# A change to a kernel

A Trainium2 kernel in raw Bass. Each change is traced through the code before it is run; then its result is given, and at the end why.

## The inputs

From the reference program:

~~~python
kernel_name = 'mk_gps_d2_gnn_r8_0c73e1'
~~~

The reference program's inputs, by name, type and shape:

~~~text
x: float32 [6250, 256]
src: int32 [200000]
dst: int32 [200000]
L0_gnn_W: float32 [256, 64]
L0_gnn_b: float32 [64]
L0_gnn_a_src: float32 [4, 64]
L0_gnn_a_dst: float32 [4, 64]
L0_mix_w_qkv: float32 [768, 256, 5]
L0_mix_bn_gamma: float32 [768]
L0_mix_bn_beta: float32 [768]
L0_mix_w_dw: float32 [768, 1, 5]
L0_mix_w_pw: float32 [768, 32, 1]
L0_mix_w_res: float32 [256, 512, 1]
L0_mix_b_res: float32 [256]
L0_ffn_Wg: float32 [256, 8]
L0_ffn_bg: float32 [8]
L0_ffn_bias: float32 [8]
L0_ffn_W1: float32 [8, 256, 512]
L0_ffn_b1: float32 [8, 512]
L0_ffn_W2: float32 [8, 512, 256]
L0_ffn_b2: float32 [8, 256]
L1_gnn_W: float32 [256, 256]
L1_gnn_attn_fc: float32 [4, 128]
L1_gnn_ln_gamma: float32 [256]
L1_gnn_ln_beta: float32 [256]
L1_gnn_ffn_w: float32 [256, 256]
L1_gnn_ffn_b: float32 [256]
L1_mix_Wqkv: float32 [256, 768]
L1_mix_Wproj: float32 [256, 256]
L1_mix_bproj: float32 [256]
L1_mix_ln_g: float32 [256]
L1_mix_ln_b: float32 [256]
L1_mix_Wg1: float32 [256, 64]
L1_mix_bg1: float32 [64]
L1_mix_Wg2: float32 [64, 256]
L1_mix_bg2: float32 [256]
L1_ffn_Wr: float32 [256, 8]
L1_ffn_br: float32 [8]
L1_ffn_W1: float32 [8, 256, 256]
L1_ffn_b1: float32 [8, 256]
L1_ffn_g1: float32 [8, 256]
L1_ffn_be1: float32 [8, 256]
L1_ffn_m1: float32 [8, 256]
L1_ffn_v1: float32 [8, 256]
L1_ffn_W2: float32 [8, 256, 256]
L1_ffn_b2: float32 [8, 256]
L1_ffn_g2: float32 [8, 256]
L1_ffn_be2: float32 [8, 256]
L1_ffn_m2: float32 [8, 256]
L1_ffn_v2: float32 [8, 256]
L1_ffn_Wo: float32 [8, 256, 256]
L1_ffn_bo: float32 [8, 256]
~~~

## The kernel

This version passes the check below. Parts that the changes do not touch are left out, as marked.

~~~python
import itertools
import math
import numpy as np
import concourse.bass as bass
from concourse import mybir
from contextlib import ExitStack, contextmanager
F32 = mybir.dt.float32
BF16 = mybir.dt.bfloat16
I32 = mybir.dt.int32
U32 = mybir.dt.uint32
ALU = mybir.AluOpType
ACT = mybir.ActivationFunctionType
# ... lines 13 to 22 left out
KT = 8
STEP_RING = 4
SPREAD_RING = 2
PAIR_STEPS = -(-EJ // KT)
PAIRS = PAIR_STEPS * KT // 2
SINGLES = NT - 1
STEPS = PAIR_STEPS + SINGLES // KT
ENTRIES = PAIRS + SINGLES
TILES = STEPS * KT
SORTED = -(-EJ // P) * P
assert SINGLES % KT == 0 and PAIR_STEPS % STEP_RING == 0
# ... lines 34 to 46 left out
    def __init__(self, eng, sem, per=0, turn=None):
        self.eng, self.sem, self.n, self.per, self.turn = eng, sem, 0, per, turn
# ... lines 49 to 89 left out
    g.before = sb("before", [P, P])
# ... lines 91 to 134 left out
        def sem(name):
            return own.enter_context(semaphore(nc, name))
# ... lines 137 to 347 left out
def stage_sort(nc, g, x, src, dst, guest):
# ... lines 349 to 365 left out
    with stage(nc) as own:
        def sb(name, shape, dt=F32):
            return own.enter_context(nc.sbuf_tensor(name, shape, dt))
        def sem(name):
            return own.enter_context(semaphore(nc, name))
# ... lines 371 to 409 left out
        with nc.allow_non_contiguous_dma(reason="small columns"), nc.Block() as block:
            @block.sync
            def _(sp):
# ... lines 413 to 419 left out
                for c, (g0, g1) in enumerate(LISTS):
# ... lines 421 to 440 left out
            def _(act):
# ... lines 442 to 449 left out
                for n, (what, k, _) in enumerate(steps):
                    for h in range(2):
                        to = keys[now[h]]
                        for c, (g0, g1) in enumerate(CHUNKS[h]):
# ... lines 454 to 470 left out
                for c, (g0, g1) in enumerate(LISTS):
# ... lines 472 to 474 left out
                for c, (g0, g1) in enumerate(LISTS):
# ... lines 476 to 479 left out
            def _(pe):
                def turn(h, n, of):
                    pe.wait_ge(done[h], n + 1)
                    for c, (g0, g1) in enumerate(CHUNKS[h]):
# ... lines 484 to 488 left out
                for n, (what, k, _) in enumerate(steps):
# ... lines 490 to 521 left out
                for c, (g0, g1) in enumerate(LISTS):
# ... lines 523 to 528 left out
            def _(dve):
# ... lines 530 to 550 left out
                def exchange_both_ways(of, to, lo, hi, k, bit):
                    def part(t, d):
                        v = t[:, lo:hi].rearrange("p (h d m two l) -> p h d m two l", d=2, m=1 << (k - bit - 1), two=2, l=1 << bit)
                        return v[:, :, d, :, 0, :], v[:, :, d, :, 1, :]
                    for d in range(2):
                        (a0, a1), (b0, b1) = part(of, d), part(to, d)
# ... lines 557 to 592 left out
                def list_edges(lo, hi, key, part, down):
                    row, edge = part.bitcast(I32), key.bitcast(I32)
# ... lines 595 to 604 left out
                    link(nc.vector.scalar_tensor_tensor(part, loc, float(1 - P), loc, ALU.add, ALU.mult))
                    link(nc.vector.tensor_scalar(part, part, float(P), own_pad[:, 0:1], ALU.mult, ALU.min))
                    link(nc.vector.tensor_tensor(col, col, part, ALU.max))
# ... lines 608 to 633 left out
                link(nc.vector.tensor_scalar(cum[:, :], ps_a[:, 0:NT], -0.5, 0.5 * P * EJ, ALU.mult, ALU.add))
                dve.sem_inc(ends, 1)
                link(nc.vector.tensor_copy(start_i[:, :], cum[:, 0:SINGLES]))
                link(nc.vector.tensor_single_scalar(start_i[:, :], start_i[:, :], 7, ALU.logical_shift_right))
                nc.vector.tensor_copy(tile_of[:, :], start_i[:, :])
                link(nc.vector.tensor_single_scalar(odd_i[:, :], start_i[:, :], 1, ALU.bitwise_and))
                link(nc.vector.tensor_copy(odd[:, :], odd_i[:, :]))
                link(nc.vector.tensor_tensor(block_of[:, PAIRS:ENTRIES], single_no[:, :], odd[:, :], ALU.add))
                nc.vector.tensor_tensor(tile_hot[:, :, :], tile_of[:, :].unsqueeze(1).to_broadcast([P, GROUPS, SINGLES]),
                                        lane_of[:, :].unsqueeze(2).to_broadcast([P, GROUPS, SINGLES]), ALU.is_equal).then_inc(hot_made, 1)
                real_keys(G4, EJ)
                link(nc.vector.memset(keys[1][:, EJ:SORTED].bitcast(I32), LAST_KEY))
                sign_keys(G4, SORTED)
                runs_of_128(G4, SORTED)
                finish(1)
                for k in range(8, TOP + 1):
                    if k == TOP:
                        ready(0)
                        ready(1)
                        of, to = keys[now[0]], keys[1 - now[0]]
                        (l0, l1), (h0, h1) = SPANS
                        n = h1 - h0
                        nc.vector.tensor_tensor(to[:, l0:l0 + n], of[:, l0:l0 + n], of[:, h0:h1], ALU.min)
                        nc.vector.tensor_tensor(to[:, h0:h1], of[:, l0:l0 + n], of[:, h0:h1], ALU.max)
                        link(nc.vector.tensor_copy(to[:, l0 + n:l1], of[:, l0 + n:l1]))
                        now[0], now[1] = 1 - now[0], 1 - now[1]
                    for h in range(2):
                        if k < TOP:
                            ready(h)
                            merge(h, reversed(range(min(k - 7, 10))))
                        else:
                            merge(h, reversed(range(10)))
                    if k < TOP:
                        for h in range(2):
                            ready(h)
                            merge(h, reversed(range(7)))
                assert now[0] == now[1] and 2 * len(steps) == guest.LAST_SLOT
                link(nc.vector.tensor_scalar(own_pad[:, :], g.lane[:, :], float(NT * P), None, ALU.add))
                of, other = keys[now[0]], keys[1 - now[0]]
                list_edges(0, 2 * PAIRS, of[:, 0:2 * PAIRS], other[:, 0:2 * PAIRS], block_of[:, 0:PAIRS])
                dve.sem_inc(listed, 1)
                guest.moments(dve)
                dve.wait_ge(fetched, 1)
                link(nc.vector.tensor_copy(of[:, 2 * PAIRS:TILES], ps_t[:, 0:SINGLES]))
                list_edges(2 * PAIRS, TILES, of[:, 2 * PAIRS:TILES], other[:, 2 * PAIRS:TILES], None)
                dve.sem_inc(listed, 1)
def stage_aggregate(nc, g, tag, table, width, shared, rows, row_list, acc, top, guest):
    TURNS = -(-STEPS // STEP_RING)
    ENDING = STEPS - (TURNS - 1) * STEP_RING
    VW = width - 4
    PARTS = 3
    TOPPED = not shared
    SC = 12 if TOPPED else 8
    with stage(nc) as own:
        def sb(name, shape, dt=F32):
            return own.enter_context(nc.sbuf_tensor(name + tag, shape, dt))
        def sem(name):
            return own.enter_context(semaphore(nc, name + tag))
        got = sb("got", [P, STEP_RING, KT, width])
        st_idx = sb("st_idx", [P, STEP_RING, KT], I32)
        spread = sb("spread", [P, SPREAD_RING, KT * P], BF16)
        hot = sb("hot", [P, 2, KT, P])
        hot_t = sb("hot_t", [P, 2, KT, P], BF16)
        weighted = sb("weighted", [P, 2, KT, AW])
        z = sb("z", [P, KT, 4])
        z2 = sb("z2", [P, KT, 4])
        row_score = sb("row_score", [P, KT, SC])
        rest = weighted[:, 0, :, :].rearrange("p k c -> p (k c)")[:, 0:NTP * SC].rearrange("p (t c) -> p t c", c=SC)
        split = sb("score_split", [P, NTP, PARTS, SC], BF16)
        ps_s = own.enter_context(nc.psum_tensor("ps_score" + tag, [P, 512], F32))
        ps_g = own.enter_context(nc.psum_tensor("ps_sum" + tag, [P, 2, 512], F32))
        ps_w = own.enter_context(nc.psum_tensor("ps_weight" + tag, [P, 512], F32))
        weights = ps_w[:, 0:KT * 4].rearrange("p (k c) -> p k c", c=4)
        SP = PARTS * SC
        scores = ps_s[:, 0:KT * SP].rearrange("p (k a) -> p k a", a=SP)
        BEHIND = KT * SP
        count_to = ps_s[:, BEHIND:BEHIND + P]
        high, peak = (ps_s[:, BEHIND + P + k * KT * 4:BEHIND + P + (k + 1) * KT * 4].rearrange("p (k c) -> p k c", c=4) for k in range(2))
        idx_staged, hot_ready, hot_t_ready = sem("idx_staged"), sem("hot_ready"), sem("hot_t_ready")
        spread_in = [sem(f"spread_in{r}") for r in range(SPREAD_RING)]
        scored, z_ready, w_ready, scaled = sem("scored"), sem("z_ready"), sem("w_ready"), sem("scaled")
        summed, added, chain, cleared = sem("summed"), sem("added"), sem("z_chain"), sem("acc_cleared")
        parted, parts_made = sem("part_chain"), sem("score_parts")
        gathered = [sem(f"gathered{r}") for r in range(STEP_RING)]
        guest.enter(own)
        block = own.enter_context(nc.Block())
        def blocks_of(pair, count, engine):
            _, values = nc.values_load_multi_w_load_instructions(
                g.pair_block[0:1, ds(pair, count)], engines=(engine,), min_val=0, max_val=NT - 1,
                skip_runtime_bounds_check_because="stage_sort bounds every block number by NT - 1 before it is listed")
            return values
        def later(turn, r, by):
            return turn + (r + by) // STEP_RING, (r + by) % STEP_RING
        def exists(last, r, by):
            return not last or r + by < ENDING
        def steps_of(last):
            return range(ENDING if last else STEP_RING)
        def entries(i):
            return KT // 2 if not isinstance(i, int) or i < PAIR_STEPS else KT
        def first_entry(i):
            if not isinstance(i, int) or i < PAIR_STEPS:
                return i * (KT // 2)
            return PAIRS + (i - PAIR_STEPS) * KT
        def low(i):
            return range(entries(i) // 2)
        def high_of(i):
            return range(entries(i) // 2, entries(i))
        def all_turns(eng, one_turn):
            guest.phase = "first"
            one_turn(0, True, False)
            for lo, hi, guest.phase in guest.spans:
                if hi - lo == 1:
                    one_turn(lo, False, False)
                else:
                    with eng.Fori(lo, hi) as turn:
                        one_turn(turn, False, False)
            guest.phase = "last"
            one_turn(TURNS - 1, False, True)
        @block.gpsimd
        def _(pool):
            def gather(turn, r, first):
                j = turn * STEP_RING + r
# ... lines 756 to 763 stand in the diff
            for r in range(STEP_RING):
                gather(0, r, True)
            with pool.Fori(1, TURNS - 1) as turn:
                for r in range(STEP_RING):
                    gather(turn, r, False)
            for r in steps_of(True):
                gather(TURNS - 1, r, False)
        @block.sync
        def _(sp):
            def load(turn, r, first):
                i = turn * STEP_RING + r
                if not (first and r < SPREAD_RING):
                    sp.wait_ge(hot_t_ready, i - (SPREAD_RING - 1))
                sp.dma_start(spread[:, r % SPREAD_RING, :], row_list[ds(i, 1), :].to_broadcast([P, KT * P])).then_inc(spread_in[r % SPREAD_RING], 16)
            def one_turn(turn, first, last):
                for r in steps_of(last):
                    load(turn, r, first)
                    guest.load(sp, turn, r)
            all_turns(sp, one_turn)
        @block.scalar
        def _(act):
            def stage_idx(turn, r):
                nc.scalar.copy(st_idx[:, r, :], g.col_idx[:, ds((turn * STEP_RING + r) * KT, KT)]).then_inc(idx_staged, 1)
            def weigh(turn, r, first):
                i = turn * STEP_RING + r
                act.wait_ge(z_ready, i + 1)
                nc.scalar.activation(weights, z[:, :, :], ACT.Exp).then_inc(w_ready, 1)
                if not (first and r < 2):
                    act.wait_ge(summed, first_entry(i - 1))
                nc.scalar.activation(weighted[:, r % 2, :, 256:AW], z[:, :, :], ACT.Exp).then_inc(w_ready, 1)
            def one_turn(turn, first, last):
                for r in steps_of(last):
                    if not isinstance(turn, int) or (turn + 1) * STEP_RING + r < STEPS:
                        stage_idx(turn + 1, r)
                    if exists(last, r, 1):
                        t, q = later(turn, r, 1)
                        weigh(t, q, first and r + 1 < STEP_RING)
                    guest.scalar(act, turn, r)
            for r in range(STEP_RING):
                stage_idx(0, r)
            weigh(0, 0, True)
            all_turns(act, one_turn)
        @block.tensor
        def _(pe):
            def score(turn, r, first):
                i = turn * STEP_RING + r
                blocks = blocks_of(first_entry(i), entries(i), mybir.EngineType.PE)
                pe.wait_ge(hot_t_ready, i + 1)
                if not (first and r == 0):
                    pe.wait_ge(z_ready, i)
                for k in range(KT):
                    b = blocks[k * entries(i) // KT]
                    last = nc.tensor.matmul(scores[:, k, :], hot_t[:, r % 2, k, :],
                                            split[:, :, :, :].rearrange("p t a c -> p (t a c)")[:, ds(b * SP, SP)],
                                            start=True, stop=True)
                last.then_inc(scored, 1)
            def sum_up(turn, r, first, half):
                i = turn * STEP_RING + r
                if 0 in half:
                    pe.wait_ge(hot_ready, i + 1)
                    pe.wait_ge(scaled, i + 1)
                for p in half:
                    if not (first and r == 0 and p < 2):
                        pe.wait_ge(added, first_entry(i) + (p - 1))
                    n = KT // entries(i)
                    for k in range(n * p, n * p + n):
                        last = nc.tensor.matmul(ps_g[:, p % 2, 0:AW], hot[:, r % 2, k, :], weighted[:, r % 2, k, :],
                                                start=(k == n * p), stop=(k == n * p + n - 1))
                    last.then_inc(summed, 1)
            def one_turn(turn, first, last):
                for r in steps_of(last):
                    sum_up(turn, r, first, low(turn * STEP_RING + r))
                    if exists(last, r, 2):
                        t, q = later(turn, r, 2)
                        score(t, q, first and r + 2 < STEP_RING)
                    guest.tensor(pe, turn, r)
                    sum_up(turn, r, first, high_of(turn * STEP_RING + r))
            pe.wait_ge(parts_made, 1)
            score(0, 0, True)
            score(0, 1, True)
            all_turns(pe, one_turn)
        @block.vector
        def _(dve):
            def one_hot(turn, r, first):
                i = turn * STEP_RING + r
                if not (first and r == 0):
                    dve.wait_ge(scored, i + 1)
                nc.vector.tensor_tensor(hot[:, r % 2, :, :], count_to.unsqueeze(1).to_broadcast([P, KT, P]),
                                        g.row_loc[:, ds(i * KT, KT)].unsqueeze(2).to_broadcast([P, KT, P]),
                                        ALU.is_equal).then_inc(hot_ready, 1)
            def one_hot_t(turn, r):
                i = turn * STEP_RING + r
                dve.wait_ge(spread_in[r % SPREAD_RING], (turn * (STEP_RING // SPREAD_RING) + r // SPREAD_RING) * 16 + 16)
                nc.vector.tensor_scalar(hot_t[:, r % 2, :, :].rearrange("p k n -> p (k n)"), spread[:, r % SPREAD_RING, :],
                                        g.lane[:, 0:1], None, ALU.is_equal).then_inc(hot_t_ready, 1)
            def exponents(turn, r):
                i = turn * STEP_RING + r
                link = Chain(dve, chain, 5 if TOPPED else 2, i)
                d = got[:, r, :, VW:width]
                dve.wait_ge(gathered[r], turn * (16 * KT) + 16 * KT)
                if isinstance(i, int) and i == 0:
                    dve.wait_ge(scored, 1)
                link(nc.vector.tensor_reduce(row_score[:, :, :], scores.rearrange("p k (a c) -> p k c a", a=PARTS), AX.X, ALU.add))
                if TOPPED:
                    link(nc.vector.tensor_tensor(z2[:, :, :], d, row_score[:, :, 8:12], ALU.add))
                    link(nc.vector.tensor_tensor(peak, z2[:, :, :], peak, ALU.max))
                    nc.vector.tensor_tensor(high, d, row_score[:, :, 0:4], ALU.add).then_inc(chain, 1)
                    nc.vector.scalar_tensor_tensor(z2[:, :, :], d, 0.2, row_score[:, :, 4:8], ALU.mult, ALU.add).then_inc(chain, 1)
                    link.n = 5
                    link.wait()
                else:
                    nc.vector.tensor_tensor(high, d, row_score[:, :, 0:4], ALU.add)
                    link(nc.vector.scalar_tensor_tensor(z2[:, :, :], d, 0.2, row_score[:, :, 4:8], ALU.mult, ALU.add))
                nc.vector.tensor_tensor(z[:, :, :], z2[:, :, :], high, ALU.max).then_inc(z_ready, 1)
                link.end()
            def scale(turn, r):
                i = turn * STEP_RING + r
                dve.wait_ge(w_ready, i * 2 + 2)
                w = weights.unsqueeze(3).to_broadcast([P, KT, 4, 64])
                out = weighted[:, r % 2, :, 0:256].rearrange("p k (h d) -> p k h d", h=4)
                if shared:
                    v = got[:, r, :, 0:64].unsqueeze(2).to_broadcast([P, KT, 4, 64])
                else:
                    v = got[:, r, :, 0:256].rearrange("p k (h d) -> p k h d", h=4)
                nc.vector.tensor_tensor(out, v, w, ALU.mult).then_inc(scaled, 1)
            def add(turn, r, first, half, blocks):
                i = turn * STEP_RING + r
                for p, b in zip(half, blocks):
                    dve.wait_ge(summed, first_entry(i) + (p + 1))
                    if not (first and r == 0 and p == 0):
                        dve.wait_ge(added, first_entry(i) + p)
                    nc.vector.tensor_tensor(acc[:, ds(b * AW, AW)], acc[:, ds(b * AW, AW)], ps_g[:, p % 2, 0:AW],
                                            ALU.add).then_inc(added, 1)
            DVE = mybir.EngineType.DVE
            def one_turn(turn, first, last):
                for r in steps_of(last):
                    i = turn * STEP_RING + r
                    t, q = (turn, r - 1) if r else (turn - 1, STEP_RING - 1)
                    scale(turn, r)
                    if first and r == 0:
                        behind, blocks = 0, blocks_of(first_entry(i), len(low(i)), DVE)
                    else:
                        behind = len(high_of(i - 1))
                        blocks = blocks_of(first_entry(i) - behind, behind + len(low(i)), DVE)
                        add(t, q, first, high_of(i - 1), blocks[:behind])
                    guest.vector_first(dve, turn, r)
                    if exists(last, r, 1):
                        one_hot(*later(turn, r, 1), first and r + 1 < STEP_RING)
                    if exists(last, r, 2):
                        one_hot_t(*later(turn, r, 2))
                    if exists(last, r, 1):
                        exponents(*later(turn, r, 1))
                    add(turn, r, first, low(i), blocks[behind:])
                    guest.vector_then(dve, turn, r)
                if last:
                    half = high_of(STEPS - 1)
                    add(turn, ENDING - 1, False, half, blocks_of(first_entry(STEPS - 1) + half[0], len(half), DVE))
            def score_parts():
                link = Chain(dve, parted)
                of = rows[:, :].rearrange("p (t c) -> p t c", c=8)
                nc.vector.tensor_tensor(rest[:, :, 0:4], of[:, :, 0:4], of[:, :, 4:8], ALU.subtract)
                if TOPPED:
                    nc.vector.tensor_copy(rest[:, :, 8:12], of[:, :, 0:4])
                link(nc.vector.scalar_tensor_tensor(rest[:, :, 4:8], of[:, :, 0:4], 0.2, of[:, :, 4:8], ALU.mult, ALU.subtract))
                for part in range(PARTS):
                    link(nc.vector.tensor_copy(split[:, :, part, :], rest[:, :, :]))
                    if part < PARTS - 1:
                        link(nc.vector.tensor_tensor(rest[:, :, :], rest[:, :, :], split[:, :, part, :], ALU.subtract))
                dve.sem_inc(parts_made, 1)
            nc.vector.tensor_copy(count_to, g.iota_row[:, :]).then_inc(cleared, 1)
            nc.vector.memset(peak, -BIG).then_inc(cleared, 1)
            dve.wait_ge(cleared, 2)
            one_hot(0, 0, True)
            score_parts()
            one_hot_t(0, 0)
            one_hot_t(0, 1)
            nc.vector.memset(acc[:, :], 0.0).then_inc(cleared, 1)
            guest.prepare(dve)
            dve.wait_ge(cleared, 3)
            exponents(0, 0)
            all_turns(dve, one_turn)
            if TOPPED:
                nc.vector.tensor_copy(top[:, :, :], peak)
# ... lines 947 to 959 left out
    _, passes = nc.values_load_multi_w_load_instructions(g.passes[0:1, 0:1], min_val=1, max_val=MOST_PASSES)
# ... lines 961 to 965 left out
def stage_l0_close(nc, g, of, table, mix):
# ... lines 967 to 969 left out
    with stage(nc) as own:
        def sb(name, shape):
            return own.enter_context(nc.sbuf_tensor(name, shape, F32))
        def sem(name):
            return own.enter_context(semaphore(nc, name))
# ... lines 975 to 983 left out
        with nc.Block() as block:
# ... lines 985 to 1024 left out
            def _(dve):
# ... lines 1026 to 1036 left out
                for k in range(2):
                    for part, (at, width, of) in enumerate(((0, 512, ps_x), (512, 256, ps_r))):
                        dve.wait_ge(spread_made, 2 * k + part + 1)
# ... lines 1040 to 1071 left out
        def sem(name):
            return own.enter_context(semaphore(nc, name))
# ... lines 1074 to 1291 left out
        to, of = ((self.w1s[:, e * 2:e * 2 + 2, :], w1[e].rearrange("(c p) n -> p c n", p=P)),
                  (self.w2s[:, e * 4:e * 4 + 4, :], w2[e].rearrange("(c p) n -> p c n", p=P)),
                  (self.b1s[:, e, :], b1[e:e + 1, :].to_broadcast([P, WIDE_E])),
                  (self.b2s[:, e, :], b2[e:e + 1, :].to_broadcast([P, D])))[piece % 4]
        sp.dma_start(to, of).then_inc(self.weights_in, 16)
class TileOrder:
    def __init__(self, groups):
        ends = list(itertools.accumulate(groups))
        self.span = [(e - n, e) for n, e in zip(groups, ends)]
        self.of = [p for p, n in enumerate(groups) for _ in range(n)]
# ... lines 1302 to 1306 left out
    def starts(self, i):
        for p, (a, b) in enumerate(self.span):
# ... lines 1309 to 1311 left out
    def share(self, i, ahead, part):
# ... lines 1313 to 1316 left out
        n = max(1, b - a - 2) if part else b - a
# ... lines 1318 to 1328 left out
def stage_l0_out(nc, g, x, mix, acc, w, biases, comb, xn_rows):
# ... lines 1330 to 1333 left out
    with stage(nc) as own:
        def sb(name, shape, dt=F32):
            return own.enter_context(nc.sbuf_tensor(name + "_m", shape, dt))
        def sem(name):
            return own.enter_context(semaphore(nc, name + "_m"))
# ... lines 1339 to 1353 left out
        with nc.Block() as block:
# ... lines 1355 to 1437 left out
            def _(dve):
                link = Chain(dve, chain)
                def tell(s):
                    t = slice(s * SUP, (s + 1) * SUP)
                    part = a3[:, t, 0:D].rearrange("p t (h d) -> p t h d", h=4)
                    nc.vector.tensor_tensor(part, part, rden[:, t, :].unsqueeze(3).to_broadcast([P, SUP, 4, 64]), ALU.mult).then_inc(told, 1)
# ... lines 1444 to 1498 left out
def stage_route(nc, g, comb, inputs):
    with stage(nc) as own:
        def sb(name, shape, dt=F32):
            return own.enter_context(nc.sbuf_tensor(name, shape, dt))
        def sem(name):
            return own.enter_context(semaphore(nc, name))
# ... lines 1505 to 1538 left out
        with nc.Block() as block:
# ... lines 1540 to 1568 left out
            def _(dve):
# ... lines 1570 to 1617 left out
                for t in range(2 * NT):
# ... lines 1619 to 1622 left out
                    for v, value in enumerate((g.lane[:, 0:1], float(i + NTP * k + 1))):
# ... lines 1624 to 1641 left out
def stage_experts(nc, g, inputs, xn_rows, y_rows):
# ... lines 1643 to 1645 left out
    with stage(nc) as own:
        def sb(name, shape, dt=F32):
            return own.enter_context(nc.sbuf_tensor(name, shape, dt))
        def sem(name):
            return own.enter_context(semaphore(nc, name))
# ... lines 1651 to 1682 left out
        with nc.Block() as block:
            @block.gpsimd
            def _(pool):
                def get(j):
                    if j >= RING:
                        pool.wait_ge(x_turned, j - (RING - 1))
                    pool.nop(nofuse=True)
                    pool.indirect_dma_start(xin[:, j % RING, :], None, xn_rows,
                                            bass.IndirectOffsetOnAxis(ap=g.slot_row[:, j:j + 1], axis=0)).then_inc(loaded[j % RING], 16)
                def put(j):
                    pool.wait_ge(y_kept, j + 1)
                    pool.nop(nofuse=True)
# ... lines 1695 to 1832 left out
        def sem(name):
            return own.enter_context(semaphore(nc, name + "_e"))
# ... lines 1835 to 2109 left out
        def sem(name):
            return own.enter_context(semaphore(nc, name))
# ... lines 2112 to 2139 left out
    def out_tile(self, turn, r, behind=0):
# ... lines 2141 to 2300 left out
def stage_l1_tail(nc, g, acc, top, table, x_t, norm, w_r, b_r, comb, side):
# ... lines 2302 to 2305 left out
    with stage(nc) as own:
        def sb(name, shape, dt=F32):
            return own.enter_context(nc.sbuf_tensor(name + "_t", shape, dt))
        def sem(name):
            return own.enter_context(semaphore(nc, name + "_t"))
# ... lines 2311 to 2336 left out
        with nc.allow_non_contiguous_dma(reason="columns of weights"), nc.Block() as block:
# ... lines 2338 to 2385 left out
            def _(act):
# ... lines 2387 to 2399 left out
                for i in range(order.ticks):
                    if i >= 1 and order.chained(i - 1) is not None:
                        root(0, order.chained(i - 1))
                    for p, (a, b) in enumerate(order.span):
# ... lines 2404 to 2464 left out
            def _(dve):
                link = Chain(dve, chain)
                def tell(p):
                    a, b = order.span[p]
                    part = a3[:, a:b, 0:D].rearrange("p t (h d) -> p t h d", h=4)
                    nc.vector.tensor_tensor(part, part, ex[:, a:b, :].unsqueeze(3).to_broadcast([P, b - a, 4, 64]), ALU.mult).then_inc(told, 1)
# ... lines 2471 to 2511 left out
                for i in range(order.ticks + 1):
# ... lines 2513 to 2539 left out
                    for p, (a, b) in enumerate(order.span):
                        if i == b + 4:
                            factors(1, p)
class FfnInputs:
# ... lines 2544 to 2548 left out
        def sem(name):
            return own.enter_context(semaphore(nc, name))
# ... lines 2551 to 2560 left out
    def first(self, sp):
        self.load(sp, 0, 0)
        with self.nc.allow_non_contiguous_dma(reason="channel columns"):
            for layer, arrays in enumerate(self.bn):
                for k, a in enumerate(arrays):
# ... lines 2566 to 2568 left out
def stage_ffn(nc, g, turned, comb, inputs, out):
# ... lines 2570 to 2573 left out
    with stage(nc) as own:
        def sb(name, shape, dt=F32):
            return own.enter_context(nc.sbuf_tensor(name, shape, dt))
        def sem(name):
            return own.enter_context(semaphore(nc, name))
# ... lines 2579 to 2589 left out
        with nc.Block() as block:
# ... lines 2591 to 2604 left out
            def _(pe):
# ... lines 2606 to 2631 left out
                def expert(pair, par, final=False):
# ... lines 2633 to 2639 left out
                    pe.nop(nofuse=True)
                pe.wait_ge(w_in[0], 96)
                first_layer(0, 0, 0)
                pe.nop(nofuse=True)
# ... lines 2644 to 2649 left out
            def _(act):
# ... lines 2651 to 2654 left out
                def step(pair, par, s, first):
                    q = (pair * 2 + par) * SUPS + s
                    for l, h in enumerate((h1, h2)):
# ... lines 2658 to 2667 left out
                def own_columns(pair, par):
# ... lines 2669 to 2672 left out
                    act.nop(nofuse=True)
# ... lines 2674 to 2718 left out
def build_all(nc, A, out):
# ... lines 2720 to 2727 left out
    with ExitStack() as ctx:
        g = Space()
        g.row_list = nc.dram_tensor("row_list", [TILES // KT, KT * P], BF16).ap()
        stage_constants(nc, g, ctx)
        g.rows = ctx.enter_context(nc.sbuf_tensor("rows", [P, NTP * 8], F32))
        g.top = ctx.enter_context(nc.sbuf_tensor("top", [P, KT, 4], F32))
# ... lines 2734 to 2818 left out
~~~

## The check

Each version is built for the chip and then run in the instruction-level simulator with its race detector on. The run must end, and the outputs must be finite and agree with the reference within bounds. A version can fail by a data race, a semaphore race, a deadlock, NaN or inf, wrong values, a read of memory that it has not written, or a refusal by the build. The simulator fills memory that was never written with NaN and refuses most reads of bytes that still belong to an earlier tile. The race detector takes semaphore waits and drains, with what follows from them, as order. Queue order serves between TensorE's matmuls and transposes, except in the row-tile case below; on another engine it does not order a compute instruction's write after an earlier compute instruction's read, whatever the distance. It also counts as data races, when nothing orders them, two engines on one PSUM bank and 32-partition quadrant, reads included; two matmuls from different row tiles of one tiling mode into one bank and quadrant; and two Pool instructions in which different Q7 cores both read or both write the same 16 partitions, the cores being counted from each operand's start partition. A wait on an engine's compute instruction covers its earlier compute instructions. Most reads of SBUF or PSUM bytes last written under another tensor's name are refused, padding included.

## Change 1, to the kernel above

~~~diff
--- before.py
+++ after.py
@@ -756,8 +756,13 @@
                 pool.wait_ge(idx_staged, j + 1)
                 if not first:
                     pool.wait_ge(scaled, j - (STEP_RING - 1))
+                if not first or r > 0:
+                    t, q = (turn, r - 1) if r else (turn - 1, STEP_RING - 1)
+                    pool.wait_ge(gathered[q], t * (16 * KT) + 16 * (KT - 1))
                 pool.nop(nofuse=True)
                 for k in range(KT):
+                    if k == KT // 2:
+                        pool.wait_ge(gathered[r], turn * (16 * KT) + 16 * (k - 1))
                     pool.indirect_dma_start(got[:, r, k, :], None, table,
                                             bass.IndirectOffsetOnAxis(ap=st_idx[:, r, k:k + 1], axis=0))\
                         .then_inc(gathered[r], 16)
~~~

### Trace

1. The diff has one hunk, in `gather` of `stage_aggregate`, on the Pool queue. First addition: for every step but the very first, `pool.wait_ge(gathered[q], t * (16 * KT) + 16 * (KT - 1))`, with q the previous ring slot. Second addition: before k = 4, `pool.wait_ge(gathered[r], turn * (16 * KT) + 16 * (k - 1))`. Semaphores touched: `gathered[0..3]`. No buffer, shape or index changes.

2. Numbers. KT = 8, so each step adds 8 × 16 = 128 to its `gathered[r]`. The previous step's wait asks t·128 + 112, that is seven of eight gathers' worth. The mid-step wait asks turn·128 + 48, three of the four gathers issued so far.

3. Can either wait block for ever? Step (0,0): `first` is True and r = 0, so the first wait is skipped. Gathers k = 0..3 are issued, adding up to 64; the wait at k = 4 asks 48, which is reached. Step (0,1): q = 0, t = 0, asks 112 of `gathered[0]`; all eight were issued, total 128. A middle trip inside `pool.Fori(1, TURNS - 1)`, r = 0: t = turn − 1, q = 3, asks (turn − 1)·128 + 112; slot 3 of turn − 1 was fully issued before. r = 2: t = turn, q = 1, asks turn·128 + 112, already issued. Last turn: `gather(TURNS - 1, r, False)` follows the same form. All increments awaited come from DMAs already issued, which need nothing more from Pool. No deadlock follows.

4. Is the expression legal with a loop variable? `turn` is a Fori value; `turn * (16 * KT) + 16 * KT` already stands in `exponents` inside a loop on the Vector engine, and `pool.wait_ge(idx_staged, j + 1)` takes an expression on Pool. `(turn - 1) * 128 + 112` is of the same affine kind; `one_turn` on Vector also passes `turn - 1` through `add`. With r = 0 and turn = TURNS − 1 it is an integer. Legal.

5. Do the waits meet different increments? Question: at k = 4, four gathers k = 0..3 of one slot are in flight, all on `gathered[r]`, and the wait asks for 48 of 64. Each gather runs over up to 16 DMA engines that post +1 each; the Trainium skill's DMA page says that when two DMAs in flight share one semaphore, a wait below the full count can be met by a later DMA's early engine completions while an earlier one has not landed. So 48 can be reached by gathers 0, 1, 2, or by 0, 1, 3, or a mixture. That is a wait that different increments can meet.

6. Does anything order those four before the wait? Between them stand only `indirect_dma_start` calls; `pool.nop(nofuse=True)` stands before the loop and orders no completion. The same page says nothing orders DMAs across engines, and completion is not queue order. So nothing closes it.

7. The original waits on this semaphore: `dve.wait_ge(gathered[r], turn * (16 * KT) + 16 * KT)` asks the full 128 of the turn. Before the next turn's gathers on that slot, Pool waits `scaled` to j − 3, which follows Vector having passed that full wait. So the full wait was met only by the complete set of eight: no ambiguity there, and the passing version was clean. Both new waits differ in that they ask for a partial total.

8. Across steps the first wait has the same property: 112 of 128 on slot q with gathers 4..7 of that slot possibly outstanding; any seven of eight satisfy it. No data is consumed on the strength of either wait: Vector still waits for 128, and `got[:, r, k, :]` is guarded by `scaled`. So values stay right, and no data race arises.

9. Correction to the harmlessness in step 8: the check fails a version on a semaphore race regardless of whether data depends on it, since it names that as a fault separate from data races. The partial wait at k = 4 of the very first step is already ambiguous: increments of gathers 0..3 are unordered against a threshold of 48.

10. Other places: descriptor memory, operands and slots are unchanged. The instruction beside the first new wait is `pool.wait_ge(scaled, ...)`, with the nop after it; the new mid-loop wait precedes a DMA with no nop between, which affects only issue, as the staged index is already waited for by `idx_staged`.

11. Weighing: the waits terminate and data order is intact, so D, F and B drop out. What remains is a wait at a partial count of a semaphore with several unordered DMAs in flight, met first in step (0,0) and certain on every schedule. The forecast is a semaphore race.

Verdict before the run: it fails with a semaphore race (chance of passing: 12 in 100).

### Result

The version failed with a semaphore race.

~~~text
SemaphoreRace: Pool (I-3800) waits for semaphore $115 gathered0_0 >= 48, which can be met by Pool (I-3788) (incremented it to 16), Pool (I-3791) (incremented it to 32), Pool (I-3794) (incremented it to 48) and also by Pool (I-3791) (incremented it to 32), Pool (I-3794) (incremented it to 48), Pool (I-3797) (incremented it to 64): on hardware the wait may pass after either.
~~~

## Trying a fix

Step 5 found it: I-3788, I-3791, I-3794 and I-3797 are gathers k = 0 to 3 on `gathered0_0`, and I-3800 asks 48 of their 64. Step 8's 112 of 128 on `gathered[q]` has the same slip. Both thresholds must count every gather issued on their semaphore.

~~~diff
--- before.py
+++ after.py
@@ -759,9 +759,9 @@
                 if not first or r > 0:
                     t, q = (turn, r - 1) if r else (turn - 1, STEP_RING - 1)
-                    pool.wait_ge(gathered[q], t * (16 * KT) + 16 * (KT - 1))
+                    pool.wait_ge(gathered[q], t * (16 * KT) + 16 * KT)
                 pool.nop(nofuse=True)
                 for k in range(KT):
                     if k == KT // 2:
-                        pool.wait_ge(gathered[r], turn * (16 * KT) + 16 * (k - 1))
+                        pool.wait_ge(gathered[r], turn * (16 * KT) + 16 * k)
                     pool.indirect_dma_start(got[:, r, k, :], None, table,
                                             bass.IndirectOffsetOnAxis(ap=st_idx[:, r, k:k + 1], axis=0))\
~~~

At k = 4 the wait asks turn·128 + 64, all that was issued on the slot; the next step asks t·128 + 128, again the whole total. Later increments come from gathers issued after these waits, so only one set can meet each. Every awaited gather is already issued, so no deadlock follows. The in-flight limit stays. The remaining risk is another fault that the first message hid in the loop. Chance of passing: 92 in 100.

The patched version passed the check.

The run confirms that both full-count waits build, end and leave no race; the patched version was not run on a chip, and neither wait was tested alone. The patch cures the fault but adds more order than needed: the change let one gather's worth of increments stay outstanding on the semaphore of each wait, and now none may. So "The in-flight limit stays" is false: at most four gathers are now in flight, where the change let at least one earlier gather stay in flight beside four new ones. The word "must" in the plan is too strong as well: a semaphore of its own for the gather that may stay outstanding, with Vector waiting on it too, would also settle which increments each wait counts.

## Why change 1 failed

An increment that a wait did not count is safe when it is ordered after the wait or after the increments that the wait counted; here, with four gathers in flight and 48 asked, the fourth's is neither. Before the change only Vector waited on `gathered[r]`, for the full 128·(turn + 1), and `scaled` kept the next round's gathers behind that wait.

On a chip the wait really can pass early, as the Trainium skill's DMA page says of DMAs sharing a semaphore. It only throttles issue, though: the data is read after Vector's full wait, so only the checker objects.

The trace in hindsight. The forecast was right. Steps 5 and 6 decided it and hold: a partial count was asked on one semaphore, and nothing orders the gathers in flight on it.

The result confirms that the ambiguity is met at the first step's wait for 48. It does not report the wait for 112 of step 8; the patched version raises that one to the full 128 too, so no run shows it alone. The failing run stopped at the semaphore, so there the absence of a data race and of a deadlock, steps 3 and 8, rested on the code. The patched version ran to its end with the same gathers and Vector's wait unchanged, which agrees with those steps, though its two waits are stronger.

To carry over. When a change adds a wait on a semaphore shared by several DMAs in flight, check that only one set of increments can meet it: that holds when every increment that it does not count is ordered after the wait or after the increments that it counts. Where nothing orders the DMAs in flight, that means the sum of all issued so far, or separate semaphores, even where only issue is being throttled.
